# A change to a kernel

A Trainium2 kernel in raw Bass. Each change is traced through the code before it is run; then its result is given, and at the end why.

## The inputs

From the reference program:

~~~python
kernel_name = 'mk_lm_tower_d2_tok_ids768_r4_0ce7c9'
~~~

The reference program's inputs, by name, type and shape:

~~~text
x: int32 [4, 1024]
L0_tok_weight: float32 [192, 50257]
L0_attn_W_qkv: float32 [12, 16, 48]
L0_attn_b_qkv: float32 [12, 48]
L0_attn_W_out: float32 [192, 192]
L0_attn_b_out: float32 [192]
L0_ffn_router_w: float32 [192, 8]
L0_ffn_router_b: float32 [8]
L0_ffn_w1: float32 [8, 192, 512]
L0_ffn_w2: float32 [8, 192, 512]
L0_ffn_w3: float32 [8, 512, 192]
L1_attn_w_qkv: float32 [576, 192]
L1_attn_b_qkv: float32 [576]
L1_attn_w_proj: float32 [192, 192]
L1_attn_b_proj: float32 [192]
L1_attn_projection: float32 [64, 16]
L1_ffn_w_router: float32 [8, 192]
L1_ffn_expert_bias: float32 [8]
L1_ffn_Wg: float32 [8, 384, 192]
L1_ffn_Wu: float32 [8, 384, 192]
L1_ffn_Wd: float32 [8, 192, 384]
L1_ffn_sg: float32 [384, 192]
L1_ffn_su: float32 [384, 192]
L1_ffn_sd: float32 [192, 384]
~~~

## The kernel

This version passes the check below. Parts that the changes do not touch are left out, as marked.

~~~python
from contextlib import ExitStack, contextmanager
import numpy as np
import concourse.bass as bass
from concourse import mybir
F32 = mybir.dt.float32
BF16 = mybir.dt.bfloat16
I32 = mybir.dt.int32
U32 = mybir.dt.uint32
ALU = mybir.AluOpType
ACT = mybir.ActivationFunctionType
AX = mybir.AxisListType
P = 128
D = 192
DB = D - P
B, S = 4, 1024
T = B * S
NT = T // P
CT = 4
CHUNK = CT * P
TB = S // P
H, HD = 12, 16
GH = 4
NG = H // GH
# ... lines 24 to 27 left out
PARTS = 3
# ... lines 29 to 35 left out
START = 1
CHUNKS = NT // CT
# ... lines 38 to 40 left out
class Semaphores:
# ... lines 42 to 44 left out
    def take(self, started, from_zero=()):
        made = [self.nc.alloc_semaphore(n) for n in (*started, *from_zero)]
        self.by_name.update(zip((*started, *from_zero), made))
        self.waiting = made[:len(started)]
        return made
# ... lines 50 to 55 left out
        for sem in self.waiting:
# ... lines 57 to 60 left out
def numbered(names, n):
    return [f"{name}{i}" for name in names.split() for i in range(n)]
class Chain:
    def __init__(self, eng, sem, per_turn=0, turn=0):
        self.eng, self.sem, self.base, self.n, self.per_turn = eng, sem, turn * per_turn, 0, per_turn
    def __call__(self, ins):
        self.n += 1
        ins.then_inc(self.sem, 1)
        self.eng.wait_ge(self.sem, START + self.base + self.n)
def sems(new_sem, names):
    return {n: new_sem(n) for n in names.split()}
def layer_norm_stats(nc, dve, link, tiles, stats, mv, var_eps, var_ready):
    dve.nop(nofuse=True)
    for j, tile in enumerate(tiles):
        last = nc.vector.bn_stats(stats[:, j, :], tile)
    link(last)
    dve.nop(nofuse=True)
    for j in range(len(tiles)):
        last = nc.vector.bn_aggr(mv[:, j, :], stats[:, j, :])
    link(last)
    nc.vector.tensor_scalar(var_eps, mv[:, :, 1], EPS, None, ALU.add).then_inc(var_ready, 1)
def layer_norm_apply(nc, link, tiles, normed, mv, var_eps, std, tmp):
    link(nc.vector.reciprocal(tmp, std))
    link(nc.vector.tensor_tensor(tmp, tmp, var_eps, ALU.mult))
    link(nc.vector.tensor_tensor(tmp, tmp, std, ALU.add))
    link(nc.vector.tensor_scalar(tmp, tmp, 0.5, None, ALU.mult))
    link(nc.vector.reciprocal(tmp, tmp))
    for j, tile in enumerate(tiles):
        last = nc.vector.tensor_scalar(normed[:, j, :], tile, mv[:, j, 0:1], tmp[:, j:j + 1],
                                       ALU.subtract, ALU.mult)
    return last
def pipeline(eng, turns, start, step, finish):
    def turn(i):
        step((1, i), (0, i), (0, i + 1))
        step((0, i + 1), (1, i), (1, i + 1))
    start()
    step((0, 0), None, (1, 0))
    with eng.Fori(0, turns - 1) as i:
        turn(i)
    step((1, turns - 1), (0, turns - 1), None)
    finish()
# ... lines 102 to 116 left out
def embed_and_project(nc, a, s):
    with ExitStack() as ctx:
        new_sem = s.semaphores
        def sb(name, shape, dt=F32):
            return ctx.enter_context(nc.sbuf_tensor("ep_" + name, shape, dt))
        h, v_nat, ps = s.h, s.v_nat, s.psum
# ... lines 123 to 129 left out
        stats = sb("stats", [P, 2, CT, 6])
        mv = sb("mv", [P, 2, CT, 2])
        var_eps = sb("var_eps", [P, 2, CT])
        std = sb("std", [P, 2, CT])
        tmp = sb("tmp", [P, 2, CT])
# ... lines 135 to 140 left out
        two = {n: [new_sem(f"ep_{n}{u}") for u in range(2)] for n in
               ("var", "std", "xn", "xt_ps", "xt", "v_ps", "high", "middle", "low")}
# ... lines 143 to 145 left out
        PS_XA, PS_XB, PS_QK, PS_V = 0, 1, 2, 5
# ... lines 147 to 190 left out
        def _(dve):
            nc.vector.memset(xt_b[DB:DB + 1, :, :], 1.0).then_inc(m["ep_ones"], 1)
            def norm(c):
                k, u = divmod(c, 2)
                link = Chain(dve, m["ep_link"], 7, c)
                tiles = [h[:, c * CT + j, :] for j in range(CT)]
                for j in range(CT):
                    dve.wait_ge(gathered[u * CT + j], 16 * (k + 1))
                layer_norm_stats(nc, dve, link, tiles, stats[:, u], mv[:, u], var_eps[:, u], two["var"][u])
# ... lines 200 to 223 left out
        def _(act):
# ... lines 225 to 247 left out
            def copy_v(c, half):
                k, u = divmod(c, 2)
                act.wait_ge(two["v_ps"][u], START + 2 * k + half + 1)
                first = c * CT + 2 * half
# ... lines 252 to 306 left out
def softmax_attention(nc, a, s):
    with ExitStack() as ctx:
        new_sem = s.semaphores
        def sb(name, shape, dt=F32):
            return ctx.enter_context(nc.sbuf_tensor("sa_" + name, shape, dt))
        ps, v_nat, attn = s.psum, s.v_nat, s.attn
# ... lines 313 to 341 left out
        UNITS = GH * TB * 2
        AHEAD = 5
        PER = UNITS // STEPS
        before = max_units(0, 0, UNITS) + [("rows", 0, 0), ("rows", 0, 1)] + max_units(1, 0, AHEAD * PER)
# ... lines 346 to 487 left out
        def _(act):
# ... lines 489 to 500 left out
            def copy_out(b, g, half, last):
                act.wait_ge(pv_done[g], START + STEPS * b + TB * (half + 1))
# ... lines 503 to 508 left out
                nc.scalar.copy(out_t[:, half, :], ps[:, OUT, :]).then_inc(out_copied[half], 1)
# ... lines 510 to 606 left out
            turns(pe, sequence)
def close_attention(nc, a, s):
    with ExitStack() as ctx:
        new_sem = s.semaphores
        def sb(name, shape, dt=F32):
            return ctx.enter_context(nc.sbuf_tensor("ca_" + name, shape, dt))
# ... lines 613 to 622 stand in the diff
        var_eps = sb("var_eps", [P, 2, CT])
        std = sb("std", [P, 2, CT])
# ... lines 625 to 638 stand in the diff
        def _(sp):
            for dst, src in s.expert_weights:
# ... lines 641 to 726 stand in the diff
            pe.wait_ge(ones, START + 2)
            def transposes(src, bank_a, bank_b):
                for j in range(CT):
# ... lines 730 to 778 stand in the diff
    def __init__(self, a, sb, new_sem, work):
        self.xt = sb("xt", [P, 2, T])
        self.up_a, self.up_b, self.down = (sb("up_a", [P, 2, F1]), sb("up_b", [P, F1]), sb("down", [P, self.PARTS, D]))
        self.loads = up_loads((self.up_a[:], self.up_b[:]), a["e1_up_a"][:, :, E], a["e1_up_b"][:, :, E])
        self.loads.append((self.down[:], a["e1_down"][:, E]))
        assert len(self.loads) == self.LOADS
# ... lines 785 to 787 left out
        (self.loaded, self.gate_ps, self.up_ps, self.silu_done, self.up_left, self.g_done, self.down_done,
         self.y_copied, self.y_added) = (new_sem("sh_" + n) for n in (
             "loaded", "gate_ps", "up_ps", "silu", "up_left", "g", "down", "y_copied", "y_added"))
    def units(self, first, last):
        return range(first * self.PARTS, last * self.PARTS)
# ... lines 793 to 798 left out
def up_loads(tiles, up_a, up_b):
    full, half = tiles
    return [(full[:, 0], up_a[:, 0]), (full[0:DB, 1], up_a[DB:P, 1]), (full[DB:P, 1], up_b[:, 1]),
            (half[DB:P], up_b[:, 0]), (half[0:DB], up_a[0:DB, 1])]
def shared_up(nc, pe, s, n):
    sh, ps = s.shared, s.psum
    chunk, f = divmod(n, sh.PARTS)
# ... lines 806 to 814 left out
def shared_down(nc, pe, s, n):
    sh, ps = s.shared, s.psum
    chunk, f = divmod(n, sh.PARTS)
    y = sh.banks(n)[2]
    if f == 0:
        pe.wait_ge(sh.y_copied, START + 2 * chunk)
    pe.wait_ge(sh.g_done, START + n + 1)
    for j in range(CT):
        last = nc.tensor.matmul(ps[:, y + j // 2, j % 2 * D:(j % 2 + 1) * D], sh.g[:, n % 2, j * P:(j + 1) * P],
                                sh.down[:, f, :], start=(f == 0 and j % 2 == 0), stop=(f == sh.PARTS - 1),
                                skip_group_check=True)
    last.then_inc(sh.down_done, 1)
def shared_silu(nc, act, s, n):
    sh, ps = s.shared, s.psum
# ... lines 829 to 832 left out
    sh, ps = s.shared, s.psum
# ... lines 834 to 838 left out
def shared_add(nc, dve, s, chunk):
    sh, ps = s.shared, s.psum
    y = sh.banks(chunk * sh.PARTS)[2]
    dve.wait_ge(sh.down_done, START + sh.PARTS * (chunk + 1))
    for half in range(2):
        tiles = s.h[:, chunk * CT + 2 * half:chunk * CT + 2 * half + 2, :]
        nc.vector.tensor_tensor(tiles, tiles, ps[:, y + half, 0:2 * D].rearrange("p (t d) -> p t d", d=D),
                                ALU.add).then_inc(sh.y_copied, 1)
# ... lines 847 to 849 left out
def route(nc, a, s, layer, k_top):
    with ExitStack() as ctx:
        new_sem = s.semaphores
        def sb(name, shape, dt=F32):
            return ctx.enter_context(nc.sbuf_tensor(f"ro{layer}_" + name, shape, dt))
# ... lines 855 to 858 left out
        ps = s.psum
# ... lines 860 to 897 left out
        m = {n: new_sem(f"ro{layer}_{n}") for n in
             ("chain", "shifted", "exps", "chosen", "ranks", "bias", "blocks_found", "lanes_set", "tiles_set",
              "slots_found", "table")}
# ... lines 901 to 914 left out
        def _(pool):
# ... lines 916 to 923 left out
            def add_y(chunk):
                sh = s.shared
                pool.wait_ge(sh.y_copied, START + 2 * (chunk + 1))
                tiles = s.h[:, chunk * CT:(chunk + 1) * CT, :].rearrange("p t d -> p (t d)")
                nc.gpsimd.tensor_tensor(tiles, tiles, sh.y[:], ALU.add).then_inc(sh.y_added, 1)
# ... lines 929 to 935 left out
        def _(pe):
# ... lines 937 to 954 left out
            else:
                done = 0
                shared_up(nc, pe, s, shared_units[0])
                for i, n in enumerate(shared_units):
# ... lines 959 to 963 left out
                    elif i > RANKS_AFTER + 1:
                        table(done, table_until(i))
                        done = table_until(i)
        @block.scalar
        def _(act):
            act.wait_ge(m["shifted"], START + 1)
            nc.scalar.activation(exps[:], shifted[:], ACT.Exp).then_inc(m["exps"], 1)
            def leave_up(n):
# ... lines 972 to 974 left out
                nc.scalar.copy(sh.up[:, n % 2, :], ps[:, sh.banks(n)[1], :]).then_inc(sh.up_left, 1)
            def copy_y(chunk):
                sh = s.shared
                act.wait_ge(sh.down_done, START + sh.PARTS * (chunk + 1))
                act.wait_ge(sh.y_added, START + chunk - CHUNK0)
# ... lines 980 to 991 left out
            done = 0
            for i, n in enumerate(shared_units):
# ... lines 994 to 997 left out
                if i > RANKS_AFTER + 1:
                    set_tiles(done, table_until(i))
                    done = table_until(i)
# ... lines 1001 to 1003 left out
        def _(dve):
# ... lines 1005 to 1042 left out
            for e in range(E):
                last = nc.vector.tensor_tensor_scan(run_sum[:, e, :], all_ones[:, 0:KT], tile_sum[:, :, e], 0.0,
                                                    ALU.mult, ALU.add)
            link(last)
            link(nc.vector.tensor_scalar(n_blocks[:], run_sum[:, :, KT - 1], float(P - 1), None, ALU.add))
# ... lines 1048 to 1050 left out
            link(nc.vector.tensor_tensor_scan(end_block[:], all_ones[:, 0:E], n_blocks[:], 0.0, ALU.mult, ALU.add))
# ... lines 1052 to 1055 left out
            link(nc.vector.tensor_tensor(place[:], place[:], ps[:, PS_RANKS, 0:KT * E].rearrange("p (t e) -> p t e", e=E),
                                         ALU.add))
            link(nc.vector.tensor_tensor(place[:], place[:], over(start_row[:].unsqueeze(1), kte), ALU.add))
            link(nc.vector.tensor_tensor(place[:], place[:], chosen[:].rearrange("p k t e -> p (k t) e"), ALU.mult))
            link(nc.vector.tensor_reduce(place_f[:], place[:], AX.X, ALU.add))
            link(nc.vector.tensor_copy(place_i[:], place_f[:]))
            link(nc.vector.tensor_scalar(place_i[:], place_i[:], P.bit_length() - 1, None, ALU.arith_shift_right))
# ... lines 1063 to 1068 stand in the diff
                    dve.wait_ge(m["table"], START + i - TABLE_BUFS + BATCH)
                nc.vector.tensor_tensor(in_block[:, bufs, :], over(block_f.unsqueeze(1), [P, BATCH, NBLK]),
                                        over(place_block[:, tiles].unsqueeze(2), [P, BATCH, NBLK]), ALU.is_equal
                                        ).then_inc(m["blocks_found"], 1)
                nc.vector.tensor_tensor(in_slot[:, bufs, :], over(slot_f[:].unsqueeze(1), [P, BATCH, P]),
                                        over(place_slot[:, tiles].unsqueeze(2), [P, BATCH, P]), ALU.is_equal
# ... lines 1075 to 1081 left out
            link(nc.vector.tensor_reduce(owner[:], reached[:], AX.X, ALU.add))
# ... lines 1083 to 1086 left out
            link(nc.vector.tensor_tensor(row_sum[:], row_sum[:], ps[:, PS_TABLE, NBLK:2 * NBLK], ALU.add))
# ... lines 1088 to 1099 left out
def experts(nc, a, s, layer, k_top, x_tokens, y_rows, out):
    with ExitStack() as ctx:
        new_sem = s.semaphores
        def sb(name, shape, dt=F32):
            return ctx.enter_context(nc.sbuf_tensor(f"ex{layer}_" + name, shape, dt))
# ... lines 1105 to 1108 left out
        ps = s.psum
        up_a, up_b, down = s.up_a, s.up_b, s.down
        x = sb("x", [P, 2, D])
        tokens = sb("tokens", [P, 4], U32)
# ... lines 1113 to 1119 left out
        (x_ps, xt_done, half_done, gate_ps, silu_done, up_ps, g_done, y_ps, y_done,
         w_a_done, w_b_done, tokens_taken) = (new_sem(f"ex{layer}_{n}") for n in (
             "x_ps", "xt", "half", "gate_ps", "silu", "up_ps", "g", "y_ps", "y", "w_a", "w_b", "tokens_taken"))
        x_landed = [new_sem(f"ex{layer}_x_landed{u}", start=0) for u in range(2)]
        y_scattered = [new_sem(f"ex{layer}_y_scattered{u}", start=0) for u in range(2)]
        if layer == 1:
            BUFS = 4
            rows = s.attn[:].rearrange("p (b k j) d -> p b k j d", b=BUFS, k=k_top)
            landed = [new_sem(f"ex_landed{p}") for p in range(BUFS)]
            mixed, out_stored = new_sem("ex_mixed"), new_sem("ex_out_stored")
            mixing = new_sem("ex_mixing")
# ... lines 1131 to 1137 left out
        def _(pool):
# ... lines 1139 to 1161 left out
            for u in range(2):
                pool.wait_ge(s.x_saved[u], START + 16 * B)
# ... lines 1164 to 1178 left out
        def _(sp):
# ... lines 1180 to 1196 left out
            if layer == 1:
# ... lines 1198 to 1206 left out
                sp.wait_ge(out_stored, START + 16 * CHUNKS)
        @block.scalar
        def _(act):
            def copy_x(k):
                act.wait_ge(x_ps, START + k + 1)
                act.wait_ge(up_ps, START + 2 * k)
                nc.scalar.copy(xt[:].rearrange("p u v c -> p (u v c)"), ps[:, PS_X, :]).then_inc(xt_done, 1)
# ... lines 1214 to 1222 left out
            def step(k):
                for u in range(2):
                    activate(k, u)
                    half_weights(k + 1, u)
                copy_x(k + 1)
# ... lines 1228 to 1241 left out
        def _(dve):
# ... lines 1243 to 1248 left out
            def take_y(k, u):
# ... lines 1250 to 1252 left out
                nc.vector.tensor_copy(to_rows[:, u:u + 1], s.slot_rows[:, bass.ds(2 * k + u, 1)]).then_inc(y_done, 1)
# ... lines 1254 to 1260 left out
            def step(k, following):
                for u in range(2):
                    product(k, u)
                    if following:
                        full_weights(k + 1, u)
                for u in range(2):
                    take_y(k, u)
# ... lines 1268 to 1279 left out
            def choice_weights():
                link = Chain(dve, new_sem("ex_gates"))
# ... lines 1282 to 1305 left out
            for n in behind:
                shared_product(nc, dve, s, n)
                chunk, f = divmod(n, SharedExpert.PARTS)
# ... lines 1309 to 1313 left out
            if layer == 1:
                for c in range(chunks_mixed, CHUNKS):
                    mix(c)
                dve.wait_ge(mixed, START + CHUNKS)
                shared_add(nc, dve, s, CHUNKS - 1)
        @block.tensor
        def _(pe):
# ... lines 1321 to 1340 left out
            def half_rows(k):
                pe.wait_ge(xt_done, START + k + 1)
                pe.wait_ge(w_b_done, START + 2 * (k + 1))
                for u in range(2):
                    if not isinstance(k, int) or k > 0:
                        pe.wait_ge(g_done, START + 2 * (k - 1) + u + 1)
                    for c in range(FC):
                        cols = slice(c * P, (c + 1) * P)
                        for bank, v, rows_of in ((PS_GATE, 1, HIGH), (PS_UP, 0, LOW)):
                            last = nc.tensor.matmul(ps[:, bank + u, cols], w_b[rows_of, u, cols], xt[rows_of, u, v, :],
                                                    start=(c == 0), stop=False, skip_group_check=True)
                last.then_inc(half_done, 1)
            def full_rows(k):
                for u in range(2):
                    pe.wait_ge(w_a_done, START + 2 * k + u + 1)
                    for v, bank, done in ((0, PS_GATE, gate_ps), (1, PS_UP, up_ps)):
# ... lines 1357 to 1360 left out
                        last.then_inc(done, 1)
            def down_project(k, u, w):
                pe.wait_ge(g_done, START + 2 * k + u + 1)
                if not isinstance(k, int) or k > 0:
                    pe.wait_ge(y_done, y_taken(k - 1, u))
                for c in range(FC):
                    last = nc.tensor.matmul(ps[:, PS_Y + u, 0:D], g[:, u, c * P:(c + 1) * P], w.down(u, c),
                                            start=(c == 0), stop=(c == FC - 1))
                last.then_inc(y_ps, 1)
            def step(k, following):
                w = Weights(k)
                full_rows(k)
# ... lines 1373 to 1384 stand in the diff
                    if n < units[-1]:
                        shared_up(nc, pe, s, n + 1)
                    shared_down(nc, pe, s, n)
            for u in range(2):
                load_owner(0, u)
# ... lines 1390 to 1395 left out
            step(0, True)
            with pe.Fori(1, PAIRS - 1) as k:
                step(k, True)
            step(PAIRS - 1, False)
# ... lines 1400 to 1403 left out
def relu_attention_and_close(nc, a, s, y_rows):
    with ExitStack() as ctx:
        new_sem = s.semaphores
        def sb(name, shape, dt=F32):
            return ctx.enter_context(nc.sbuf_tensor("ra_" + name, shape, dt))
        h, attn, ps, sh = s.h, s.attn, s.psum, s.shared
# ... lines 1410 to 1415 left out
        R = 32
# ... lines 1417 to 1424 left out
        stats = sb("stats", [P, 2, CT, 6])
        mv = sb("mv", [P, 2, CT, 2])
        var_eps = sb("var_eps", [P, 2, CT])
        std = sb("std", [P, 2, CT])
        tmp = sb("tmp", [P, 2, CT])
# ... lines 1430 to 1441 left out
        rows = attn[:, 2 * CT:4 * CT, :].rearrange("p (u j) d -> p u j d", u=2)
# ... lines 1443 to 1445 left out
        rows_ta = sb("rows_ta", [P, 2, CHUNK])
        rows_tb = sb("rows_tb", [DB + 1, 2, CHUNK])
        x2 = s.x2
# ... lines 1449 to 1453 left out
        landed = [new_sem(f"ra_landed{u}") for u in range(2)]
        ones_row, chain2, var2, std2_done, x2_done = (new_sem("rc_" + n) for n in (
            "ones", "chain", "var", "std", "x2"))
        weights, out_weights = s.relu_weights, s.out_weights
        (halved, zeroed, chain, mixing, mixed, mixed_first, var, ln_std, normed, xt_full, xt_done, accumulated, ctx_copied,
         context_ready) = (new_sem("ra_" + n) for n in (
             "halved", "zeroed", "chain", "mixing", "mixed", "mixed_first", "var", "std", "normed", "xt_full", "xt",
             "accumulated", "ctx_copied", "context_ready"))
        ring_full, ring_free = ([new_sem(f"ra_{n}{i}") for i in range(SLOTS)] for n in ("ring_full", "ring_free"))
# ... lines 1463 to 1496 left out
        def _(sp):
# ... lines 1498 to 1509 left out
            tokens = s.x_tokens[1].rearrange("(t p) d -> p t d", p=P)
            for c in range(CHUNKS):
                sp.wait_ge(x2_done, START + c + 1)
                sp.dma_start(tokens[:, c * CT:(c + 1) * CT, :], x2[:, c % 2]).then_inc(s.x_saved[c % 2], 16)
        WEIGHTS = 14 * 16
        @block.gpsimd
        def _(pool):
            def close_experts(c):
                u = c % 2
                pool.wait_ge(landed[u], START + 16 * (c // 2 + 1))
                chunk = slice(c * CT, (c + 1) * CT)
# ... lines 1521 to 1525 left out
                nc.gpsimd.tensor_tensor(h[:, chunk, :], h[:, chunk, :], rows[:, u], ALU.add).then_inc(mixed, 1)
# ... lines 1527 to 1532 left out
        def _(dve):
            link = Chain(dve, chain)
            nc.vector.memset(rows_tb[DB:DB + 1, :, :], 1.0).then_inc(ones_row, 1)
            dve.wait_ge(weights, START + WEIGHTS)
            nc.vector.tensor_scalar(half_bias[:], bias[:], NORM, None, ALU.mult).then_inc(halved, 1)
            def close_experts(c):
                dve.wait_ge(landed[c % 2], START + 16)
                chunk = slice(c * CT, (c + 1) * CT)
# ... lines 1541 to 1543 left out
                nc.vector.tensor_tensor(h[:, chunk, :], h[:, chunk, :], rows[:, c % 2], ALU.add).then_inc(mixed_first, 1)
            def tiles_of(c):
                return [h[:, c * CT + j, :] for j in range(CT)]
# ... lines 1547 to 1554 left out
            def normalise(c):
# ... lines 1556 to 1559 left out
                layer_norm_apply(nc, link, tiles_of(c), xn[:, u], mv[:, u], var_eps[:, u], std[:, u],
                                 tmp[:, u]).then_inc(normed, 1)
            link2 = Chain(dve, chain2)
            def add_out(c):
                for i in range(2):
                    unit = ("po", c, i)
                    dve.wait_ge(*full(unit))
                    tiles = h[:, c * CT + 2 * i:c * CT + 2 * i + 2, :]
# ... lines 1568 to 1663 left out
        def _(act):
# ... lines 1665 to 1687 left out
            def copy_rows(c):
                if c >= 2:
                    act.wait_ge(*full(("po", c - 2, 1)))
                for i, dst in enumerate((rows_ta[:, c % 2, :], rows_tb[0:DB, c % 2, :])):
                    unit = ("rows", c, i)
                    act.wait_ge(*full(unit))
                    nc.scalar.copy(dst, ps[0:(P, DB)[i], bank(unit), :]).then_inc(ring_free[bank(unit)], 1)
            def copy_x2(c):
                for w in range(2):
                    unit = ("x2", c, w)
                    act.wait_ge(*full(unit))
                    nc.scalar.copy(sh.xt[:, w, c * CHUNK:(c + 1) * CHUNK], ps[:, bank(unit), :]
                                   ).then_inc(ring_free[bank(unit)], 1)
            def copy_logits(c):
                unit = ("lg", c, 0)
                act.wait_ge(*full(unit))
                nc.scalar.copy(s.logits[:, c * CT:(c + 1) * CT, :],
                               ps[:, bank(unit), 0:CT * E].rearrange("p (t e) -> p t e", e=E)
                               ).then_inc(ring_free[bank(unit)], 1)
# ... lines 1707 to 1755 left out
        def _(pe):
# ... lines 1757 to 1797 left out
            def of_pair(p, k):
                if p < PA:
                    rows_of = slice(p * R, (p + 1) * R)
                    return rows_of, feat_a[rows_of, p * P:(p + 1) * P], 1 if k else 0
                i = p - PA
                rows_of = slice(k * DB + i * R, k * DB + (i + 1) * R)
                return rows_of, feat_b[rows_of, k, i * P:(i + 1) * P], 2
            def q_features(c):
                for pairs in (range(PA), range(PA, PAIRS)):
                    claim([("qf", c, p) for p in pairs])
                    for p in pairs:
                        rows_of, feat, r = of_pair(p, 0)
# ... lines 1810 to 1812 left out
            def k_features(c):
                for r in range(3):
                    pe.wait_ge(*left(("qk", c, r)))
                for pairs in (range(PA), range(PA, PAIRS)):
                    claim([("kf", c, p) for p in pairs])
                    for j in range(CT):
                        toks = slice(j * P, (j + 1) * P)
                        for p in pairs:
                            rows_of, feat, r = of_pair(p, 1)
# ... lines 1822 to 1826 left out
            def accumulate(c):
# ... lines 1828 to 1836 left out
                for j in range(CT):
                    first, final = u == 0 and j == 0, u == 1 and j == CT - 1
# ... lines 1839 to 1879 left out
            def transpose_rows(c):
                for i in range(2):
                    pe.wait_ge(*left(("out", c, i)))
                transpose_tiles(attn[:, c % 2 * CT:(c % 2 + 1) * CT, :], close_units(c, ["rows"]),
                                (slice(0, P), slice(P, D)))
            def transpose_x2(c):
                pe.wait_ge(x2_done, START + c + 1)
                transpose_tiles(x2[:, c % 2], close_units(c, ["x2"]), (slice(0, P), slice(DB, D)))
            def project_out(c):
                if c == 0:
                    pe.wait_ge(out_weights, START + 128)
                    pe.wait_ge(ones_row, START + 1)
                for i in range(2):
                    pe.wait_ge(*left(("rows", c, i)))
                for i in range(2):
                    unit = ("po", c, i)
                    claim([unit])
                    for j in range(2):
                        toks = slice((2 * i + j) * P, (2 * i + j + 1) * P)
                        dst = ps[:, bank(unit), j * D:(j + 1) * D]
                        nc.tensor.matmul(dst, rows_ta[:, c % 2, toks], wo_a[:], start=True, stop=False)
                        last = nc.tensor.matmul(dst, rows_tb[:, c % 2, toks], wo_b[:], start=False, stop=True)
                    last.then_inc(ring_full[bank(unit)], 1)
            def compute_logits(c):
                for w in range(2):
                    pe.wait_ge(*left(("x2", c, w)))
                unit = ("lg", c, 0)
                claim([unit])
                for j in range(CT):
                    toks = slice(c * CHUNK + j * P, c * CHUNK + (j + 1) * P)
                    dst = ps[:, bank(unit), j * E:(j + 1) * E]
                    nc.tensor.matmul(dst, sh.xt[:, 0, toks], wr_a[:], start=True, stop=False)
                    last = nc.tensor.matmul(dst, sh.xt[HIGH, 1, toks], wr_b[HIGH], start=False, stop=True)
                last.then_inc(ring_full[bank(unit)], 1)
# ... lines 1914 to 1944 left out
            pe.wait_ge(xt_done, START + 2 * CHUNKS)
            pe.wait_ge(ctx_copied, START + B)
# ... lines 1947 to 2008 left out
LASTING = (numbered("stacks_loaded", NG) + numbered("ep_sent x0_saved x1_saved", 2) + ["out_weights", "relu_weights"]
           + ["experts0_loaded", "experts1_loaded"]
           + ["sh_" + n for n in ("loaded", "gate_ps", "up_ps", "silu", "up_left", "g", "down", "y_copied", "y_added")])
EMBED = (["ep_" + n for n in ("ids", "weights", "ones", "ident", "qk_ps", "v_left", "link", "pool_link", "rest")]
         + numbered("ep_var ep_std ep_xn ep_xt_ps ep_xt ep_v_ps ep_high ep_middle ep_low", 2),
         numbered("ep_gathered", TB))
# ... lines 2015 to 2022 stand in the diff
def experts_names(layer):
    names = [f"ex{layer}_{n}" for n in ("x_ps", "xt", "half", "gate_ps", "silu", "up_ps", "g", "y_ps", "y", "w_a",
                                        "w_b", "tokens_taken")]
    if layer == 1:
        names += numbered("ex_landed", 4) + ["ex_mixed", "ex_out_stored", "ex_mixing", "ex_gates"]
    return names, numbered(f"ex{layer}_x_landed ex{layer}_y_scattered", 2)
RELU = (["ra_" + n for n in ("halved", "zeroed", "chain", "mixing", "mixed", "mixed_first", "var", "std", "normed",
                             "xt_full", "xt", "accumulated", "ctx_copied", "context_ready")]
        + ["rc_" + n for n in ("ones", "chain", "var", "std", "x2")] + numbered("ra_landed", 2)
        + numbered("ra_ring_full ra_ring_free", 6),)
@contextmanager
def expert_weights(nc, a, s, layer):
    up_a, up_b, down = (a[f"e{layer}_{n}"] for n in ("up_a", "up_b", "down"))
    F = up_a.shape[3]
    with ExitStack() as ctx:
        def sb(name, shape):
            return ctx.enter_context(nc.sbuf_tensor(f"w_e{layer}_{name}", shape, F32))
        s.up_a, s.up_b, s.down = sb("up_a", [P, 2, E, F]), sb("up_b", [P, E, F]), sb("down", [P, E, F // P, D])
        s.expert_weights = up_loads((s.up_a[:], s.up_b[:]), up_a[:, :, 0:E], up_b[:, :, 0:E])
        s.expert_weights.append((s.down[:], down[:, 0:E]))
        s.n_expert_loads = len(s.expert_weights)
        s.experts_loaded = s.semaphores(f"experts{layer}_loaded")
        s.x_saved = [s.semaphores(f"x{layer}_saved{u}") for u in range(2)]
        yield
def tower(nc, a, out):
    with ExitStack() as ctx:
        def sb(name, shape, dt=F32):
            return ctx.enter_context(nc.sbuf_tensor(name, shape, dt))
# ... lines 2051 to 2053 left out
        s.psum = ctx.enter_context(nc.psum_tensor("psum", [P, 8, 512], F32))
        s.h = sb("h", [P, NT, D])
        s.attn = sb("attn", [P, NT, D])
        s.ident = sb("ident", [P, P])
        s.logits = sb("logits", [P, NT, E])
# ... lines 2059 to 2068 left out
        sem = s.semaphores = Semaphores(nc)
        lasting = sem.take(LASTING)
        sem.following = sem.take(*EMBED)
        engines = (nc.sync, nc.scalar, nc.vector, nc.tensor)
        for n, started in enumerate(lasting + sem.waiting):
            engines[n % len(engines)].sem_inc(started, START)
        nc.all_engine_barrier()
        s.out_weights, s.relu_weights = sem("out_weights"), sem("relu_weights")
        s.loaded = [sem(f"stacks_loaded{g}") for g in range(NG)]
        s.parts_sent = [sem(f"ep_sent{u}") for u in range(2)]
        with (nc.sbuf_tensor("v_nat", [P, NT, D], F32) as s.v_nat,
              nc.sbuf_tensor("q_main", [P, NG, GH // 2, S], BF16) as s.q_main,
              nc.sbuf_tensor("q_rest", [P, NG, GH // 2, S], BF16) as s.q_rest,
              nc.sbuf_tensor("k_main", [P, NG, GH // 2, S], BF16) as s.k_main,
              nc.sbuf_tensor("k_rest", [P, NG, GH // 2, S], BF16) as s.k_rest,
              nc.sbuf_tensor("qk_split", [P, 2, 3, PARTS, CHUNK], BF16) as s.qk_split):
            sem.ahead(*ATTENTION)
# ... lines 2086 to 2092 stand in the diff
            route(nc, a, s, 0, 1)
            sem.ahead(*RELU)
            experts(nc, a, s, 0, 1, s.x_tokens[0], y_rows[0], out)
        with ExitStack() as layer:
            def shared_sb(name, shape):
                return layer.enter_context(nc.sbuf_tensor("sh_" + name, shape, F32))
            s.work = shared_sb("work", [P, H * CHUNK])
            s.shared = SharedExpert(a, shared_sb, sem, s.work)
# ... lines 2101 to 2106 left out
            s.x2 = layer.enter_context(nc.sbuf_tensor("x2_1", [P, 2, CT, D], F32))
            s.x_saved = [sem(f"x1_saved{u}") for u in range(2)]
            sem.ahead(*route_names(1))
            relu_attention_and_close(nc, a, s, y_rows[0])
            with expert_weights(nc, a, s, 1):
                sem.ahead(*experts_names(1))
                route(nc, a, s, 1, 2)
                sem.ahead()
                experts(nc, a, s, 1, 2, s.x_tokens[1], y_rows[1], out)
        nc.clear_and_free_semaphores(sem.stage + lasting)
        nc.all_engine_barrier()
def _layouts(x, L0_tok_weight, L0_attn_W_qkv, L0_attn_b_qkv, L0_attn_W_out, L0_attn_b_out, L0_ffn_router_w,
# ... lines 2119 to 2122 left out
    def rows_of(w, n):
# ... lines 2124 to 2181 left out
~~~

## The check

Each version is built for the chip and then run in the instruction-level simulator with its race detector on. The run must end, and the outputs must be finite and agree with the reference within bounds. A version can fail by a data race, a semaphore race, a deadlock, NaN or inf, wrong values, a read of memory that it has not written, or a refusal by the build. The simulator fills memory that was never written with NaN and refuses most reads of bytes that still belong to an earlier tile.

## Change 1, to the kernel above

~~~diff
--- before.py
+++ after.py
@@ -613,10 +613,8 @@
         h, attn, ps = s.h, s.attn, s.psum
         RB = DB + 1
         wo_a, wo_b, wr_a, wr_b = s.wo_a, s.wo_b, s.wr_a, s.wr_b
-        rows = sb("rows", [P, 2, CT, D])
         rows_ta = sb("rows_ta", [P, 2, CHUNK])
         rows_tb = sb("rows_tb", [DB + 1, 2, CHUNK])
-        x2 = s.x2
         x2_t = sb("x2_t", [P, 2, 2, CHUNK])
         stats = sb("stats", [P, 2, CT, 6])
         mv = sb("mv", [P, 2, CT, 2])
@@ -625,14 +623,14 @@
         tmp = sb("tmp", [P, 2, CT])
         weights = s.out_weights
         ones, chain = (new_sem("ca_" + n) for n in ("ones", "chain"))
-        two = {n: [new_sem(f"ca_{n}{u}") for u in range(2)] for n in
-               ("rows", "rows_ps", "rows_act", "out_ps", "var", "std", "x2", "x2_ps", "x2_act", "x2_dve",
-                "logits_ps", "logits", "added")}
+        rows_ps, out_ps, x2_done, x2_ps, logits_ps, logits_copied = (new_sem("ca_" + n) for n in (
+            "rows_ps", "out_ps", "x2", "x2_ps", "logits_ps", "logits"))
+        rows_act, var, std_done, x2_act, x2_dve, added = (new_sem("ca_" + n) for n in (
+            "rows_act", "var", "std", "x2_act", "x2_dve", "added"))
         block = ctx.enter_context(nc.Block(no_gpsimd_drain=True))
         PS_A, PS_B, PS_O, PS_XA, PS_XB, PS_L = 0, 1, 2, 4, 5, 6
-        def tiles_of(chunk, first=0, n=CT):
-            u, k = chunk
-            return bass.ds(k * TB + (u * CT + first), n)
+        def tiles_of(c, first=0, n=CT):
+            return slice(c * CT + first, c * CT + first + n)
         def x2_cols(u, w, rows_of=slice(0, P), j=0, n=CHUNK):
             return x2_t[rows_of, u, w, j:j + n]
         @block.sync
@@ -641,86 +639,70 @@
                 sp.dma_start(dst, src).then_inc(s.experts_loaded, 16)
             s.semaphores.make_ready(sp)
             tokens = s.x_tokens[0].rearrange("(t p) d -> p t d", p=P)
-            with sp.Fori(0, B) as k:
-                for u in range(2):
-                    sp.wait_ge(two["x2"][u], START + k + 1)
-                    sp.dma_start(tokens[:, tiles_of((u, k)), :], x2[:, u]).then_inc(s.x_saved[u], 16)
-        def before(sem, u, k):
-            return (sem[1], START + k) if u == 0 else (sem[0], START + k + 1)
+            for c in range(CHUNKS):
+                sp.wait_ge(x2_done, START + c + 1)
+                sp.dma_start(tokens[:, tiles_of(c), :], attn[:, tiles_of(c), :]).then_inc(s.x_saved[c % 2], 16)
         @block.gpsimd
         def _(pool):
-            def take(u, k):
-                pool.wait_ge(two["rows_ps"][u], START + k)
-                pool.nop(nofuse=True)
-                nc.gpsimd.tensor_copy(rows[:, u], attn[:, tiles_of((u, k)), :]).then_inc(two["rows"][u], 1)
-                pool.wait_ge(two["rows"][u], START + k + 1)
-            def step(this, prev, nxt):
-                if nxt:
-                    take(*nxt)
-            take(0, 0)
             s.semaphores.clear_past()
-            pipeline(pool, B, lambda: None, step, lambda: None)
         @block.vector
         def _(dve):
             nc.vector.memset(rows_tb[DB:DB + 1, :, :], 1.0).then_inc(ones, 1)
             nc.vector.memset(x2_t[DB:DB + 1, :, 1, :], 1.0).then_inc(ones, 1)
-            def copy_x2(u, k):
-                dve.wait_ge(two["x2_ps"][u], START + k + 1)
-                dve.wait_ge(two["logits_ps"][u], START + k)
+            link = Chain(dve, chain)
+            def copy_x2(c):
+                dve.wait_ge(x2_ps, START + c + 1)
+                if c >= 2:
+                    dve.wait_ge(logits_ps, START + c - 1)
                 rows_of = slice(0, DB)
-                nc.vector.tensor_copy(x2_cols(u, 1, rows_of), ps[rows_of, PS_XB, :]).then_inc(two["x2_dve"][u], 1)
-            def copy_logits(u, k):
-                dve.wait_ge(two["logits_ps"][u], START + k + 1)
-                nc.vector.tensor_copy(s.logits[:, tiles_of((u, k)), :],
+                nc.vector.tensor_copy(x2_cols(c % 2, 1, rows_of), ps[rows_of, PS_XB, :]).then_inc(x2_dve, 1)
+            def copy_logits(c):
+                dve.wait_ge(logits_ps, START + c + 1)
+                nc.vector.tensor_copy(s.logits[:, tiles_of(c), :],
                                       ps[:, PS_L, 0:CT * E].rearrange("p (t e) -> p t e", e=E)
-                                      ).then_inc(two["logits"][u], 1)
-            def step(this, prev, nxt):
-                u, k = this
-                link = Chain(dve, chain, 7, 2 * k + u)
+                                      ).then_inc(logits_copied, 1)
+            for c in range(CHUNKS):
+                u = c % 2
                 for half in range(2):
-                    dve.wait_ge(two["out_ps"][u], START + 2 * k + half + 1)
-                    tiles = h[:, tiles_of(this, 2 * half, 2), :]
+                    dve.wait_ge(out_ps, START + 2 * c + half + 1)
+                    tiles = h[:, tiles_of(c, 2 * half, 2), :]
                     nc.vector.tensor_tensor(tiles, tiles, ps[:, PS_O + half, 0:2 * D].rearrange(
-                        "p (t d) -> p t d", d=D), ALU.add).then_inc(two["added"][u], 1)
-                if prev:
-                    copy_x2(*prev)
-                dve.wait_ge(two["added"][u], START + 2 * k + 2)
-                tiles = [h[:, k * TB + (u * CT + j), :] for j in range(CT)]
-                layer_norm_stats(nc, dve, link, tiles, stats[:, u], mv[:, u], var_eps[:, u], two["var"][u])
-                dve.wait_ge(two["std"][u], START + k + 1)
-                dve.wait_ge(two["x2_ps"][u], START + k)
-                dve.wait_ge(s.x_saved[u], START + 16 * k)
-                layer_norm_apply(nc, link, tiles, x2[:, u], mv[:, u], var_eps[:, u], std[:, u],
-                                 tmp[:, u]).then_inc(two["x2"][u], 1)
-                if prev:
-                    copy_logits(*prev)
-            def finish():
-                copy_x2(1, B - 1)
-                copy_logits(1, B - 1)
-            pipeline(dve, B, lambda: None, step, finish)
+                        "p (t d) -> p t d", d=D), ALU.add).then_inc(added, 1)
+                if c:
+                    copy_x2(c - 1)
+                dve.wait_ge(added, START + 2 * c + 2)
+                tiles = [h[:, c * CT + j, :] for j in range(CT)]
+                layer_norm_stats(nc, dve, link, tiles, stats[:, u], mv[:, u], var_eps[:, u], var)
+                dve.wait_ge(std_done, START + c + 1)
+                layer_norm_apply(nc, link, tiles, attn[:, tiles_of(c), :], mv[:, u], var_eps[:, u], std[:, u],
+                                 tmp[:, u]).then_inc(x2_done, 1)
+                if c:
+                    copy_logits(c - 1)
+            copy_x2(CHUNKS - 1)
+            copy_logits(CHUNKS - 1)
         @block.scalar
         def _(act):
-            def copy_rows(u, k):
-                act.wait_ge(two["rows_ps"][u], START + k + 1)
-                act.wait_ge(two["out_ps"][u], START + 2 * k)
-                nc.scalar.copy(rows_ta[:, u, :], ps[:, PS_A, :]).then_inc(two["rows_act"][u], 1)
-                nc.scalar.copy(rows_tb[0:DB, u, :], ps[0:DB, PS_B, :]).then_inc(two["rows_act"][u], 1)
-            def copy_x2(u, k):
-                act.wait_ge(two["x2_ps"][u], START + k + 1)
-                act.wait_ge(two["logits_ps"][u], START + k)
-                nc.scalar.copy(x2_cols(u, 0), ps[:, PS_XA, :]).then_inc(two["x2_act"][u], 1)
-            def step(this, prev, nxt):
-                u, k = this
-                if prev:
-                    copy_x2(*prev)
-                if nxt:
-                    copy_rows(*nxt)
-                act.wait_ge(two["var"][u], START + k + 1)
-                nc.scalar.activation(std[:, u], var_eps[:, u], ACT.Sqrt).then_inc(two["std"][u], 1)
-            def start():
-                act.wait_ge(ones, START + 2)
-                copy_rows(0, 0)
-            pipeline(act, B, start, step, lambda: copy_x2(1, B - 1))
+            def copy_rows(c):
+                act.wait_ge(rows_ps, START + c + 1)
+                if c >= 2:
+                    act.wait_ge(out_ps, START + 2 * (c - 1))
+                nc.scalar.copy(rows_ta[:, c % 2, :], ps[:, PS_A, :]).then_inc(rows_act, 1)
+                nc.scalar.copy(rows_tb[0:DB, c % 2, :], ps[0:DB, PS_B, :]).then_inc(rows_act, 1)
+            def copy_x2(c):
+                act.wait_ge(x2_ps, START + c + 1)
+                if c >= 2:
+                    act.wait_ge(logits_ps, START + c - 1)
+                nc.scalar.copy(x2_cols(c % 2, 0), ps[:, PS_XA, :]).then_inc(x2_act, 1)
+            act.wait_ge(ones, START + 2)
+            copy_rows(0)
+            for c in range(CHUNKS):
+                if c:
+                    copy_x2(c - 1)
+                if c + 1 < CHUNKS:
+                    copy_rows(c + 1)
+                act.wait_ge(var, START + c + 1)
+                nc.scalar.activation(std[:, c % 2], var_eps[:, c % 2], ACT.Sqrt).then_inc(std_done, 1)
+            copy_x2(CHUNKS - 1)
         @block.tensor
         def _(pe):
             pe.wait_ge(weights, START + 64)
@@ -730,49 +712,52 @@
                     nc.tensor.transpose(ps[:, bank_a, j * P:(j + 1) * P], src[:, j, 0:P], s.ident[:])
                     last = nc.tensor.transpose(ps[0:DB, bank_b, j * P:(j + 1) * P], src[:, j, P:D], s.ident[:])
                 return last
-            def transpose_rows(u, k):
-                pe.wait_ge(two["rows"][u], START + k + 1)
-                sem, done = two["rows_act"], 2 * k if u == 0 else 2 * (k + 1)
-                pe.wait_ge(sem[1 - u], START + done)
-                transposes(rows[:, u], PS_A, PS_B).then_inc(two["rows_ps"][u], 1)
-            def transpose_x2(u, k):
-                pe.wait_ge(two["x2"][u], START + k + 1)
-                pe.wait_ge(*before(two["x2_act"], u, k))
-                pe.wait_ge(*before(two["x2_dve"], u, k))
-                transposes(x2[:, u], PS_XA, PS_XB).then_inc(two["x2_ps"][u], 1)
-            def project_out(u, k):
-                pe.wait_ge(two["rows_act"][u], START + 2 * (k + 1))
-                pe.wait_ge(two["added"][1 - u], START + 2 * (k + u))
+            def transpose_rows(c):
+                if c:
+                    pe.wait_ge(rows_act, START + 2 * c)
+                transposes(attn[:, tiles_of(c), :], PS_A, PS_B).then_inc(rows_ps, 1)
+            def transpose_x2(c):
+                pe.wait_ge(x2_done, START + c + 1)
+                if c:
+                    pe.wait_ge(x2_act, START + c)
+                    pe.wait_ge(x2_dve, START + c)
+                transposes(attn[:, tiles_of(c), :], PS_XA, PS_XB).then_inc(x2_ps, 1)
+            def project_out(c):
+                u = c % 2
+                pe.wait_ge(rows_act, START + 2 * (c + 1))
+                if c:
+                    pe.wait_ge(added, START + 2 * c)
                 for half in range(2):
                     for j in range(2):
                         toks = slice((2 * half + j) * P, (2 * half + j + 1) * P)
                         dst = ps[:, PS_O + half, j * D:(j + 1) * D]
                         nc.tensor.matmul(dst, rows_ta[:, u, toks], wo_a[:], start=True, stop=False)
                         last = nc.tensor.matmul(dst, rows_tb[:, u, toks], wo_b[:], start=False, stop=True)
-                    last.then_inc(two["out_ps"][u], 1)
-            def compute_logits(u, k):
-                pe.wait_ge(two["x2_act"][u], START + k + 1)
-                pe.wait_ge(two["x2_dve"][u], START + k + 1)
-                pe.wait_ge(*before(two["logits"], u, k))
+                    last.then_inc(out_ps, 1)
+            def compute_logits(c):
+                u = c % 2
+                pe.wait_ge(x2_act, START + c + 1)
+                pe.wait_ge(x2_dve, START + c + 1)
+                if c:
+                    pe.wait_ge(logits_copied, START + c)
                 for j in range(CT):
                     dst = ps[:, PS_L, j * E:(j + 1) * E]
                     rows_of = slice(0, RB)
                     nc.tensor.matmul(dst, x2_cols(u, 0, slice(0, P), j * P, P), wr_a[:], start=True, stop=False)
                     last = nc.tensor.matmul(dst, x2_cols(u, 1, rows_of, j * P, P), wr_b[rows_of],
                                             start=False, stop=True)
-                last.then_inc(two["logits_ps"][u], 1)
-            def step(this, prev, nxt):
-                project_out(*this)
-                if prev:
-                    transpose_x2(*prev)
-                if nxt:
-                    transpose_rows(*nxt)
-                if prev:
-                    compute_logits(*prev)
-            def finish():
-                transpose_x2(1, B - 1)
-                compute_logits(1, B - 1)
-            pipeline(pe, B, lambda: transpose_rows(0, 0), step, finish)
+                last.then_inc(logits_ps, 1)
+            transpose_rows(0)
+            for c in range(CHUNKS):
+                project_out(c)
+                if c:
+                    transpose_x2(c - 1)
+                if c + 1 < CHUNKS:
+                    transpose_rows(c + 1)
+                if c:
+                    compute_logits(c - 1)
+            transpose_x2(CHUNKS - 1)
+            compute_logits(CHUNKS - 1)
 class SharedExpert:
     PARTS = F1 // P
     LOADS = 6
@@ -1063,6 +1048,9 @@
             link(nc.vector.tensor_copy(place_block[:], place_i[:]))
             link(nc.vector.tensor_scalar(place_slot[:], place_block[:], float(P), None, ALU.mult))
             link(nc.vector.tensor_tensor(place_slot[:], place_f[:], place_slot[:], ALU.subtract))
+            if layer == 0:
+                for u in range(2):
+                    dve.wait_ge(s.x_saved[u], START + 16 * B)
             for i in range(0, KT, BATCH):
                 bufs, tiles = slice(i % TABLE_BUFS, i % TABLE_BUFS + BATCH), slice(i, i + BATCH)
                 if i >= TABLE_BUFS:
@@ -1373,12 +1361,12 @@
                 if following:
                     for u in range(2):
                         load_owner(k + 1, u)
+                down_project(k, 0, w)
                 if following:
                     transpose_x(k + 1)
-                down_project(k, 0, w)
+                down_project(k, 1, w)
                 if following:
                     half_rows(k + 1)
-                down_project(k, 1, w)
             def shared(units):
                 shared_up(nc, pe, s, units[0])
                 for n in units:
@@ -2015,8 +2003,8 @@
 ATTENTION = (numbered("sa_max_stored sa_max_loaded sa_v_ready sa_scores_done sa_exp_done sa_pv_done sa_max_done", NG)
              + numbered("sa_ring_full sa_ring_free", 3) + numbered("sa_out_copied", 2)
              + ["sa_inv_done", "sa_v_init", "sa_ones_row", "sa_constants"],)
-CLOSE = (["ca_ones", "ca_chain"] + numbered("ca_rows ca_rows_ps ca_rows_act ca_out_ps ca_var ca_std ca_x2 ca_x2_ps "
-                                            "ca_x2_act ca_x2_dve ca_logits_ps ca_logits ca_added", 2),)
+CLOSE = (["ca_" + n for n in ("ones", "chain", "rows_ps", "rows_act", "out_ps", "var", "std", "x2", "x2_ps", "x2_act",
+                              "x2_dve", "logits_ps", "logits", "added")],)
 def route_names(layer):
     return ([f"ro{layer}_{n}" for n in ("chain", "shifted", "exps", "chosen", "ranks", "bias", "blocks_found",
                                         "lanes_set", "tiles_set", "slots_found", "table")],)
@@ -2086,7 +2074,7 @@
             embed_and_project(nc, a, s)
             sem.ahead(*CLOSE)
             softmax_attention(nc, a, s)
-        with expert_weights(nc, a, s, 0), nc.sbuf_tensor("x2_0", [P, 2, CT, D], F32) as s.x2:
+        with expert_weights(nc, a, s, 0):
             sem.ahead(*route_names(0))
             close_attention(nc, a, s)
             sem.ahead(*experts_names(0))
~~~

### Trace

1. Hunks in order.
- Close setup: `rows` and `x2 = s.x2` go. The paired semaphores become single ones. `tiles_of` becomes a static slice.
- sync: 8 static stores from `attn` on `x_saved[c % 2]`.
- gpsimd: the copy of `attn` into `rows` goes; only `clear_past()` stays.
- vector: unrolled; the norm is written into `attn[:, tiles_of(c), :]`.
- scalar: unrolled `copy_rows`, `copy_x2`, Sqrt.
- tensor: unrolled; transposes read `attn`. Banks stay 0, 1, 2-3, 4, 5, 6.
- route: layer 0 vector waits on `x_saved` before the `in_block`/`in_slot` writes.
- experts: PE order becomes down 0, transpose_x, down 1, half_rows.
- `CLOSE` shrinks from 28 names to 14; the `x2_0` tensor goes.

2. Names. The code uses ones, chain, rows_ps, out_ps, x2, x2_ps, logits_ps, logits, rows_act, var, std, x2_act, x2_dve and added. That is 14, and `CLOSE` lists the same 14. `pipeline` is still defined, and no `two[...]` or `before` is left in this function. CHUNKS = 32/4 = 8 = 2B. SBUF use falls: `rows` and `x2_0` each took 2*4*192*4 = 6144 bytes per partition.

3. Does the norm overwrite `attn` chunk c before PE has read it as rows? The apply for c follows `dve.wait_ge(out_ps, START + 2 * c + half + 1)` with half = 1. That needs project_out(c), which waits `rows_act` at 2(c+1). `copy_rows(c)` waits `rows_ps` at c+1, and the last transpose of c raises it. For c = 0: transposes, rows_ps 1, rows_act 2, out_ps 2, apply. For c = 7: rows_ps 8, rows_act 16, out_ps 16. Matmuls complete in program order by the Trainium skill's TensorE page, so the last one's increment covers the group. The read is finished first.

4. Is `attn` written before `transpose_rows(0)` reads it? PE has no wait there. Formerly Pool read it at `wait_ge(two["rows_ps"][u], START + 0)`, which also ordered nothing against the writer. The writers sit in the preceding attention block, in left-out lines. `no_gpsimd_drain=True` would matter if Pool was the writer. The printed attention lines have ACT copying PSUM to `out_t`; the engine that fills `attn` is not printed. This stays an unseen point and not a finding.

5. Banks 0 and 1. transpose_rows(c) waits `rows_act` at 2c: c = 1 needs 2, both copies of chunk 0; c = 7 needs 14, both copies of chunk 6. Banks 2 and 3: project_out(c) waits `added` at 2c, both additions of c-1. Banks 4 and 5: transpose_x2(c) waits `x2_act` and `x2_dve` at c, the copies of c-1. Bank 6: compute_logits(c) waits `logits_copied` at c. Each bank is drained before its next write.

6. Two-deep SBUF buffers. `copy_rows(c)` for c >= 2 waits `out_ps` at 2(c-1): c = 2 needs 2, so project_out(0) has read slot 0; c = 7 needs 12, so chunk 5 has left slot 1. `copy_x2(c)` waits `logits_ps` at c-1: c = 2 needs 1 and c = 7 needs 6, which is logits(5). Both scalar and vector carry this. The ones rows are memset once, and partition 64 is never overwritten, since the copies stop at DB. ACT waits `ones` at START+2 before raising `rows_act`, so PE inherits that order.

7. Statistics buffers. The removed vector waits were `x2_ps` and `x_saved`, which guarded the old two-slot x2. The new destination is one distinct region per chunk, so a store never meets a second norm. Is `tmp[:, u]` rewritten while chunk c-2 still reads it? At chunk c, `copy_x2(c-1)` waits `x2_ps` at c, which needs `x2_done` at c, so all earlier applies have completed. `std[:, u]` is rewritten after `var` reaches c+1, behind linked reads of chunk c-2.

8. The transpose of x2 waits `x2_done` at c+1, and so does the store. The increment is on the last of four tensor_scalars on one in-order queue. The link chain uses `per_turn` 0 and one Chain object, 7 links a chunk: base 0, n from 1 to 56, wait at START+n. It never resets, so the counts agree.

9. Deadlock, by hand.
- PE: T0; P0 T1; P1 X0 T2 L0; P2 X1 T3 L1.
- ACT: R0; R1 S0; X0 R2 S1; X1 R3 S2.
- DVE: A0 N0; A1 X0 N1 L0; A2 X1 N2 L1.

R0 follows T0, P0 follows R0, A0 follows P0, R1 follows T1, and S0 follows the variance of chunk 0. N0 then allows PE X0. ACT X0 and DVE X0 follow; R2 needs T2, which PE issues right after X0 without a wait on DVE. L0 on PE needs both copies. S1 needs var 2, reached after DVE X0. N1 finishes and L0 is drained. P2 needs R2 and A1, both present. The middle trips repeat. At c = 7 no T8 or R8 exists, and the tail X7 matches on all three engines, L7 on PE and DVE. No cycle.

10. Semaphore race on `x_saved`? Four stores per u may be in flight at once on one semaphore. The DMA page of the Trainium skill warns that intermediate counts can be filled by a later transfer. The only waits on layer 0's pair are at START + 16*B = 64 above START, the full sum of four stores. No partial wait remains, so the total means every store has landed.

11. `clear_past()` now starts at once. Formerly `take(0, 0)` went ahead of it, waiting only on this stage's own semaphores. Its body is left out.

12. Who rewrites `attn` while the stores still read it? Route's vector code waits for all 64 on both semaphores before `in_block` and `in_slot`. Their allocation is left out. If they lie in `attn`, the added wait orders them. Any other alias in route is unseen. Can the wait hang? The SP stores were issued in the earlier block and depend on nothing in route.

13. Experts. down_project(k, 0) waits `g_done` 2k+1, and down_project(k, 1) waits 2k+2 and its `y_done`. half_rows(k+1) waits `xt_done` k+2, `w_b_done`, and `g_done` 2k+u+1. Does `g_done` 2k+2 depend on half_rows(k+1)? ACT activates (k,0) and (k,1) before `copy_x(k+1)`, and DVE does both products before take_y. Their inputs come from full_rows(k), already issued. transpose_x(k+1) comes later than before, so only ACT's `copy_x(k+1)` waits longer, after both activates. `y_ps` still counts u = 0 and then u = 1. PS_X was read out by copy_x(k), whose `xt_done` PE awaited in half_rows(k). No order was lost in the printed lines; the bodies of half_weights and the Pool step are left out.

14. Weighing. Every reused bank and slot has a matching count, and the engine orders interlock without a cycle. The riskiest new access is the norm written over `attn` while PE and the stores use it. For PE the `out_ps` wait at 2c+2 closes it; for the stores the route wait at 16*B does. What remains are unseen lines: the writer of `attn` before this block and the aliases in route. The forecast is that the version should pass.

Verdict before the run: it passes the check (chance of passing: 83 in 100).

### Result

The version passed the check. It also gave the right result on a Trainium2 chip.

## Why change 1 passed

A near version failed with a data race:

~~~text
RaceCondition: Single-core race (core 0)
WRITE(attn) without proper synchronization with prior op READ(attn) that updates x0_saved1 to 17, but this WRITE only waited on x0_saved1 >= 0. The prior op is SDMA packets on HWDGE queue of SP (qSPDynamicHW) engines 0,1,2,3,4,5,6,7,8,9,10,11,12,13,14,15 (#373 on engine 0).
Prior Instruction I-6004 :  SP DMACopy wait:S[ca_x2]>=3 out=[dt.float32@x_tokens0_set+98304:[[192, 128], [24576, 4], [1, 192]]] in=[dt.float32@attn_set+768:[[6144, 128], [192, 4], [1, 192]]] queue=qSPDynamicHW mode=Copy oob_is_err=True cce_op=AluOpType.bypass single_packet=False ant_dge_precooked=True  update:S[x0_saved1]+=16
[cut]
~~~

From that version to this one:

~~~diff
--- before.py
+++ after.py
@@ -1049,4 +1049,7 @@
             link(nc.vector.tensor_scalar(place_slot[:], place_block[:], float(P), None, ALU.mult))
             link(nc.vector.tensor_tensor(place_slot[:], place_f[:], place_slot[:], ALU.subtract))
+            if layer == 0:
+                for u in range(2):
+                    dve.wait_ge(s.x_saved[u], START + 16 * B)
             for i in range(0, KT, BATCH):
                 bufs, tiles = slice(i % TABLE_BUFS, i % TABLE_BUFS + BATCH), slice(i, i + BATCH)
~~~

The change most easily breaks where route reuses `attn`. The norm now goes into `attn[:, tiles_of(c), :]`, and SP stores `tokens` straight from it, so eight DMAs may still read `attn` after close_attention has ended. The passing kernel before the change stored from the separate `x2`, and its vector engine waited on `s.x_saved[u]` before refilling a slot. That protection is gone.

The added `dve.wait_ge(s.x_saved[u], START + 16 * B)` for both u replaces it. Each semaphore gets four stores of 16, so START + 64 = 65 is reached only when all have finished. That count comes from the code. The Trainium skill's DMA page supplies the rule: only the full count means that every share has landed, so no earlier count would do.

The near version lacks exactly this wait. Its message names I-6004, which waits `ca_x2` >= 3, reads `attn_set+768` and takes `x0_saved1` to 17. That is chunk 1: START + c + 1 = 3 and 4 * 192 = 768. A WRITE to `attn` had waited only for >= 0. The writer is cut from the message. It is likely the vector engine's `in_block` or `in_slot` write, since the three added lines stand directly before that loop; the allocation of those tensors is not printed.

PE's reads of `attn` as rows are closed by the `out_ps` wait before each norm.

The trace in hindsight. The forecast was right. Steps 10 and 12 decided it: four increments of 16 on each semaphore, and the full wait before `in_block` and `in_slot`. Step 3 closes the overwrite against PE.

Step 13 is false in "so only ACT's `copy_x(k+1)` waits longer": `half_rows(k+1)` waits `xt_done` too, and it now also stands behind `down_project(k, 1, w)`. No order is lost by that.

Step 4 (the writer of `attn`), step 11 (the body of `clear_past`), step 12 (what aliases `attn`) and the end of step 13 rested on left-out lines. The pass shows that the checker found no fault there. The near message supports the alias in step 12, though it does not name the writer.

To carry over. When a staging buffer is dropped and DMAs store directly from a longer-lived tensor, look for the next stage's first write over that tensor and check that it waits for the full count of every store semaphore.
